# Pacing of the per-tile row gathers on the Pool queue in the edge-mask phase and the four-layer convolution phase

A Trainium2 kernel in raw Bass, reviewed for correctness before it was run.

## The reference

~~~python
import numpy as np
import jax
import jax.numpy as jnp
def _softmax(x, axis=-1):
    return jax.nn.softmax(x, axis=axis)
def _gelu(x):
    return jax.nn.gelu(x, approximate=True)
def _silu(x):
    return jax.nn.silu(x)
def _sigmoid(x):
    return jax.nn.sigmoid(x)
def _layernorm(x, axis=-1, eps=1e-05):
    m = jnp.mean(x, axis=axis, keepdims=True)
    v = jnp.var(x, axis=axis, keepdims=True)
    return (x - m) / jnp.sqrt(v + eps)
def _scatter_add(tgt, idx, src, axis=0):
    return tgt.at[idx].add(src)
def _segment_sum(src, seg, n):
    return jax.ops.segment_sum(src, seg, n)
kernel_name = 'mk_gnn_preln_d2_gnn_r16_c100aa'
def setup_inputs(seed: int=0):
    np.random.seed(seed)
    _w = jnp.asarray
    def _rec_inputs():
        import jax
        import jax.numpy as jnp
        _gk = jax.random.key(seed)
        x = -0.000202 + 1 * jax.random.normal(jax.random.fold_in(_gk, 1), (6250, 128), jnp.float32)
        src = jax.random.randint(jax.random.fold_in(_gk, 2), (200000,), 0, 6250, jnp.int32)
        dst = jax.random.randint(jax.random.fold_in(_gk, 3), (200000,), 0, 6250, jnp.int32)
        _o = jnp.argsort(dst, stable=True)
        src = src[_o]
        dst = dst[_o]
        return (x, src, dst)
    x, src, dst = _rec_inputs()
    def _L0_gnn_setup():
        import jax, jax.numpy as jnp
        import numpy as np
        N_NODES = 3125
        N_EDGES = 50000
        D_IN = 128
        D_OUT = 128
        key = jax.random.key(seed)
        ks = jax.random.split(key, 6)
        x = jax.random.normal(ks[0], (N_NODES, D_IN), dtype=jnp.float32)
        edge_index = jax.random.randint(ks[1], (2, N_EDGES), 0, N_NODES, dtype=jnp.int32)
        s1 = 1.0 / np.sqrt(2 * D_IN)
        s2 = 1.0 / np.sqrt(D_IN)
        W1 = jax.random.normal(ks[2], (2 * D_IN, D_IN), dtype=jnp.float32) * s1
        b1 = jnp.zeros((D_IN,), dtype=jnp.float32)
        W2 = jax.random.normal(ks[3], (D_IN, 1), dtype=jnp.float32) * s2
        b2 = jnp.zeros((1,), dtype=jnp.float32)
        Wl = jax.random.normal(ks[4], (D_IN, D_OUT), dtype=jnp.float32) * s2
        bl = jnp.zeros((D_OUT,), dtype=jnp.float32)
        return {'x': x, 'edge_index': edge_index, 'W1': W1, 'b1': b1, 'W2': W2, 'b2': b2, 'Wl': Wl, 'bl': bl}
    _L0_gnn_all = _L0_gnn_setup()
    _L0_gnn_in = {k: v for k, v in _L0_gnn_all.items() if k in ('W1', 'b1', 'W2', 'b2', 'Wl', 'bl')}
    del _L0_gnn_all
    def _L1_gnn_setup():
        import jax, jax.numpy as jnp
        import numpy as np
        N_NODES = 3125
        N_EDGES = 37500
        D_IN = 128
        D_HID = 128
        NUM_LAYERS = 4
        def _graph_conv(x, src, dst, W, b, R, num_nodes):
            agg = jax.ops.segment_max(x[src], dst, num_segments=num_nodes)
            agg = jnp.where(jnp.isneginf(agg), 0.0, agg)
            return agg @ W + b + x @ R
        key = jax.random.key(seed)
        ks = jax.random.split(key, 8)
        x = jax.random.normal(ks[0], (N_NODES, D_IN), dtype=jnp.float32)
        edge_index = jax.random.randint(ks[1], (2, N_EDGES), 0, N_NODES, dtype=jnp.int32)
        s = 0.05
        W1 = jax.random.normal(ks[2], (D_IN, D_HID), dtype=jnp.float32) * s
        b1 = jnp.zeros((D_HID,), dtype=jnp.float32)
        R1 = jax.random.normal(ks[3], (D_IN, D_HID), dtype=jnp.float32) * s
        W2 = jax.random.normal(ks[4], (D_HID, D_HID), dtype=jnp.float32) * s
        b2 = jnp.zeros((D_HID,), dtype=jnp.float32)
        R2 = jax.random.normal(ks[5], (D_HID, D_HID), dtype=jnp.float32) * s
        return {'x': x, 'edge_index': edge_index, 'W1': W1, 'b1': b1, 'R1': R1, 'W2': W2, 'b2': b2, 'R2': R2}
    _L1_gnn_all = _L1_gnn_setup()
    _L1_gnn_in = {k: v for k, v in _L1_gnn_all.items() if k in ('W1', 'b1', 'R1', 'W2', 'b2', 'R2')}
    del _L1_gnn_all
    return {'x': x, 'src': src, 'dst': dst, 'L0_gnn_W1': _L0_gnn_in['W1'], 'L0_gnn_b1': _L0_gnn_in['b1'], 'L0_gnn_W2': _L0_gnn_in['W2'], 'L0_gnn_b2': _L0_gnn_in['b2'], 'L0_gnn_Wl': _L0_gnn_in['Wl'], 'L0_gnn_bl': _L0_gnn_in['bl'], 'L1_gnn_W1': _L1_gnn_in['W1'], 'L1_gnn_b1': _L1_gnn_in['b1'], 'L1_gnn_R1': _L1_gnn_in['R1'], 'L1_gnn_W2': _L1_gnn_in['W2'], 'L1_gnn_b2': _L1_gnn_in['b2'], 'L1_gnn_R2': _L1_gnn_in['R2']}
def reference(x, src, dst, L0_gnn_W1, L0_gnn_b1, L0_gnn_W2, L0_gnn_b2, L0_gnn_Wl, L0_gnn_bl, L1_gnn_W1, L1_gnn_b1, L1_gnn_R1, L1_gnn_W2, L1_gnn_b2, L1_gnn_R2):
    import jax
    import jax.numpy as jnp
    def _L0_gnn_ref(x, edge_index, W1, b1, W2, b2, Wl, bl):
        import jax, jax.numpy as jnp
        import numpy as np
        N_NODES = 3125
        N_EDGES = 50000
        D_IN = 128
        D_OUT = 128
        row, col = (edge_index[0], edge_index[1])
        n, d = x.shape
        xc = x[row]
        xn = x[col]
        h = jax.nn.relu(xc @ W1[:d] + xn @ W1[d:] + b1)
        mask = jax.nn.sigmoid(h @ W2 + b2)[:, 0]
        seg_sum = jax.ops.segment_sum(mask, row, num_segments=n)
        w = mask / (seg_sum[row] + 1e-09)
        agg = jax.ops.segment_sum(w[:, None] * xn, row, num_segments=n)
        deg = jax.ops.segment_sum(jnp.ones_like(mask), row, num_segments=n)
        out_emb = jnp.where((deg > 0)[:, None], 0.5 * x + 0.5 * agg, x)
        return jax.nn.relu(out_emb @ Wl + bl)
    def _L1_gnn_ref(x, edge_index, W1, b1, R1, W2, b2, R2):
        import jax, jax.numpy as jnp
        import numpy as np
        N_NODES = 3125
        N_EDGES = 37500
        D_IN = 128
        D_HID = 128
        NUM_LAYERS = 4
        def _graph_conv(x, src, dst, W, b, R, num_nodes):
            agg = jax.ops.segment_max(x[src], dst, num_segments=num_nodes)
            agg = jnp.where(jnp.isneginf(agg), 0.0, agg)
            return agg @ W + b + x @ R
        src, dst = (edge_index[0], edge_index[1])
        n = x.shape[0]
        h = jax.nn.relu(_graph_conv(x, src, dst, W1, b1, R1, n))
        for _ in range(NUM_LAYERS - 1):
            h = jax.nn.relu(_graph_conv(h, src, dst, W2, b2, R2, n))
        return h
    edge_index = jnp.stack([src, dst])
    h = jnp.maximum(_layernorm(x, axis=-1), 0.0)
    x = x + _L0_gnn_ref(h, edge_index, L0_gnn_W1, L0_gnn_b1, L0_gnn_W2, L0_gnn_b2, L0_gnn_Wl, L0_gnn_bl)
    h = jnp.maximum(_layernorm(x, axis=-1), 0.0)
    x = x + _L1_gnn_ref(h, edge_index, L1_gnn_W1, L1_gnn_b1, L1_gnn_R1, L1_gnn_W2, L1_gnn_b2, L1_gnn_R2)
    return x
_drawn_inputs = setup_inputs
def setup_inputs(seed=0):
    import zlib
    import numpy as np
    out = dict(_drawn_inputs(seed))
    spreads = {'L0_gnn_b1': (0.0, 0.8),
     'L0_gnn_bl': (0.0, 0.1),
     'L1_gnn_b1': (0.0, 0.571),
     'L1_gnn_b2': (0.0, 0.1)}
    factors = {'L0_gnn_W1': 8.0, 'L0_gnn_W2': 8.0}
    for name, (base, spread) in spreads.items():
        noise = np.random.default_rng([zlib.crc32(name.encode()), seed]).standard_normal(out[name].shape)
        drawn = base * np.exp(spread * noise) if base else spread * noise
        out[name] = jnp.asarray(drawn.astype(out[name].dtype))
    for name, factor in factors.items():
        out[name] = (out[name] * factor).astype(out[name].dtype)
    return out
~~~

## The kernel before

This version passed the check below.

Parts that the change does not touch are left out, as marked.

~~~python
import numpy as np
from contextlib import ExitStack
import concourse.bass as bass
from concourse import mybir
from concourse.alu_op_type import AluOpType as ALU
F32 = mybir.dt.float32
BF16 = mybir.dt.bfloat16
I32 = mybir.dt.int32
U8 = mybir.dt.uint8
I16 = mybir.dt.int16
F8 = mybir.dt.float8e4
ACT = mybir.ActivationFunctionType
AX = mybir.AxisListType
P = 128
NODES = 6250
EDGES = 200000
D = 128
TILES = -(-NODES // P)
NODES_PAD = TILES * P
LAST_ROWS = NODES - (TILES - 1) * P
PAD_NODE = NODES_PAD - 1
SUB = 8
CHUNKS = 2 * SUB * -(-EDGES // (P * 2 * SUB))
EDGES_PAD = P * CHUNKS
SUBS = CHUNKS // SUB
FULL_PARTS = EDGES // CHUNKS
REST = EDGES - FULL_PARTS * CHUNKS
assert FULL_PARTS == P - 1 and REST > 0 and PAD_NODE >= NODES
GROUP = 4
BLOCK = 64
NEAR = 32
LTILES = TILES + 1
SLOTS_MAX = EDGES + GROUP + EDGES // P + (GROUP + 1) * TILES + 2 * BLOCK
ZERO_ROW = NODES_PAD
TABLE_ROWS = NODES_PAD + P
BUCKETS = P
HEAD, TAIL = 4, 3
PASS = HEAD + TAIL
PASSES = TILES // PASS
assert PASSES * PASS == TILES
INFO = 4
PICK_AT = INFO + NEAR
OWN_B_AT = PICK_AT + TILES
OWN_H_AT = OWN_B_AT + D
RECORD = OWN_H_AT + D
NO_CODE = (1 << 13) - 1
assert NO_CODE // P > TILES
PITCH_BITS = 13
PITCH = 1 << PITCH_BITS
assert PITCH > ZERO_ROW + BLOCK
SPARE_GROUP = SLOTS_MAX // GROUP + 1
SLOT_GROUPS = SPARE_GROUP + BLOCK // GROUP
NEAR_ROUNDS = NEAR // 8
PICK_ROUNDS = -(-TILES // 8)
CLEARS, EARLY_CLEARS, CLEARS_AHEAD = 4 * TILES, 80, 4
BANK = 512
RANGES = 7
RANGE = TILES // RANGES
RCOLS = RANGE * P
assert RANGE * RANGES == TILES and BANK < RCOLS <= 2 * BANK and RANGE == PASS
CAP_BY_RANK = ((25, 16, 15, 14) + (13,) * 2 + (12,) * 3 + (11,) * 4 + (10,) * 5 + (9,) * 6 + (8,) * 6 + (7,) * 5
# ... lines 62 to 65 left out
CAP = tuple(CAP_BY_RANK[rank_of_place(u)] for u in range(TILES))
CAP_ALL = sum(CAP)
FIRST = tuple(sum(CAP[0:u]) for u in range(TILES))
TINY = 1e-30
# ... lines 70 to 85 left out
def gnn(nc, x_in, src_in, dst_in, w1_in, b1_in, w2_in, b2_in, wl_in, bl_in,
        gw1_in, gb1_in, gr1_in, gw2_in, gb2_in, gr2_in, out):
    def dram(name, shape, dt=F32):
        return nc.dram_tensor(name, shape, dt).ap()
# ... lines 90 to 104 left out
    with ExitStack() as whole:
        def tensors(ctx, tag=""):
            def sb(name, shape, dt=F32):
                return ctx.enter_context(nc.sbuf_tensor(name + tag, shape, dt))
            def ps(name, shape, dt=F32):
                return ctx.enter_context(nc.psum_tensor(name + tag, shape, dt))
            def sem(name):
                return ctx.enter_context(nc.semaphore(name + tag))
# ... lines 113 to 146 left out
        G_OFF, N_BLOCKS, B_OFF, QUICK_OFF, BODIES, SLOW = (
# ... lines 148 to 298 left out
        HALVES = ((0, 0, HEAD), (1, HEAD, TAIL))
# ... lines 300 to 311 left out
        with nc.cleanup_on_exit(), ExitStack() as ctx:
# ... lines 313 to 438 left out
            def _(dve):
# ... lines 440 to 507 left out
                FIRST_WORK = (PICK_ROUNDS - 1) % 2
# ... lines 509 to 794 left out
        BLOCKS_MAX = TILES + EDGES // BLOCK + 1
# ... lines 796 to 872 left out
                        sp.wait_ge(block_laid, n + 2)
                        at_group = nc.s_assert_within(
                            first + b * (BLOCK // GROUP), 0, (SLOTS_MAX - BLOCK) // GROUP,
                            skip_runtime_bounds_check_because="SLOTS_MAX bounds all tiles' slots")
                        sp.dma_start(slots[:, bass.ds(at_group * GROUP, BLOCK)],
                                     laid[:, :]).then_inc(block_written, 16)
                        sp.dma_start(slot_tile[:, bass.ds(at_group, BLOCK // GROUP)],
                                     tile_ids[0:1, bass.ds(t, 1), :].squeeze(1)).then_inc(block_written, 16)
                with is_slow(sp):
                    sp.sem_inc(block_written, 1)
                    tile_loop(sp, body)
                    total = tile_value(sp, B_OFF, LTILES - 1, BLOCKS_MAX)
                    sp.wait_ge(block_written, total * 32 + 33)
                    turn(sp, turns)
        SELECTS = RANGES * TILES
        CHUNK = RANGE
        CHUNKS_OF = TILES // CHUNK
        AT_END = SELECTS
        def ring_places(tiles, ring, flows):
            places, recent, at = [], [], 0
            for n in range(tiles):
                size = CAP[n % TILES]
                if at + size > ring:
                    at = 0
                under = [m for m, first, end in recent if first < at + size and at < end]
                recent = [r for r in recent if not (r[1] < at + size and at < r[2])] + [(n, at, at + size)]
                places.append((at, max(under + [n - flows]) + 1))
                at += size
            return places
        def landed_counts(tiles, flows):
            sums, counts = [0] * flows, []
            for n in range(tiles):
                sums[n % flows] += 16 * CAP[n % TILES]
                counts.append(sums[n % flows])
            return counts
        def reduced_at(u, lag):
            n = -(-sum(CAP[0:u + 1]) * SELECTS // CAP_ALL) + lag
            return n if n < SELECTS - 1 else AT_END
        A_RING, A_FLOWS, A_LAG, A_BEHIND, A_PICKS = 38, 10, 5, 5, 6
        A_PLACES, A_LANDED = ring_places(TILES, A_RING, A_FLOWS), landed_counts(TILES, A_FLOWS)
        WEIGHED_AT = tuple(reduced_at(u, A_LAG) for u in range(TILES))
        VALUED_AT = tuple(at + 3 if at + 3 < SELECTS else AT_END for at in WEIGHED_AT)
        TURN_AT = (5, 10)
        COLS, A_HIDDEN = 4, 5
        WIDTH = P // COLS
        FOURS = TILES // COLS * COLS
        MASK_AT = ((1, 4, 6), (3, 7, 9))
        whole_mask = ExitStack()
        mask_r = whole_mask.enter_context(nc.sbuf_tensor("mask_r", [P, TILES, TILES], F32))
        with nc.cleanup_on_exit(), ExitStack() as ctx:
            sb, ps, _ = tensors(ctx)
            sem = nc.alloc_semaphore
            own_b = sb("a_own_b", [P, TILES + 1, D])
            minus_bt = sb("a_minus_bt", [P, NODES_PAD])
            source = [sb(f"a_source{e}", [P, CHUNK, D]) for e in range(2)]
            parts = sb("a_parts", [P, TILES, 3, D], BF16)
            pick_row = [sb(f"a_pick_row{e}", [P, RCOLS], BF16) for e in range(A_PICKS)]
            choice = [sb(f"a_choice{e}", [P, CHUNK, RCOLS], F8) for e in range(3)]
            hidden = [sb(f"a_hidden{e}", [P, RCOLS]) for e in range(A_HIDDEN)]
            mask_t = sb("a_mask_t", [P, RCOLS])
            ring = sb("a_ring", [P, A_RING, D])
            value = sb("a_value", [P, CAP_ALL])
            same = sb("a_same", [P, CAP_ALL + 1])
            inner = sb("a_inner", [P, CAP_ALL])
            run = sb("a_run", [P, CAP_ALL])
            to_node = sb("a_to_node", [P, CAP_ALL])
            spare = sb("a_spare", [P, CAP_ALL])
            cell = sb("a_cell", [P, CAP_ALL], I32)
            row_at = sb("a_row_at", [P, TILES], I32)
            far_rows = sb("a_far_rows", [P, GROUP, D])
            far_slots = sb("a_far_slots", [P, GROUP], I32)
            far_tile = sb("a_far_tile", [1, 1], I32)
            far_logit = sb("a_far_logit", [P, GROUP])
            far_value = sb("a_far_value", [P, GROUP])
            far_cell = sb("a_far_cell", [P, GROUP], I32)
            w2_col = sb("a_w2_col", [P, 2 * WIDTH - 1])
            minus_w2 = sb("a_minus_w2", [P, P])
            w2_row = sb("a_w2_row", [P, D])
            b2 = sb("a_b2", [P, 1])
            wide = [ps(f"a_wide{q}", [P, 2 * BANK]) for q in range(2)]
            logits = ps("a_logits", [P, 2 * BANK])
            turned = ps("a_turned", [P, HEAD, D])
            mask_turned = ps("a_mask_turned", [P, HEAD, P])
            w2_clear = sem("a_w2_clear")
            own_loaded = [sem(f"a_own_loaded{a}") for a in range(RANGES)]
            own_turned = sem("a_own_turned")
            bt_made = sem("a_bt_made")
            source_loaded = [sem(f"a_source_loaded{e}") for e in range(2)]
            rest_made = sem("a_rest_made")
            parts_made = sem("a_parts_made")
            pick_loaded = [sem(f"a_pick_loaded{e}") for e in range(A_PICKS)]
            choice_made = sem("a_choice_made")
            choice_used = sem("a_choice_used")
            choice_stored = [sem(f"a_choice_stored{e}") for e in range(3)]
            selected = sem("a_selected")
            taken = sem("a_taken")
            dotted = sem("a_dotted")
            masks_made = sem("a_masks_made")
            masks_turned = sem("a_masks_turned")
            masks_copied = sem("a_masks_copied")
            landed = [sem(f"a_landed{f}") for f in range(A_FLOWS)]
            rows_did = sem("a_rows_did")
            cells_did = sem("a_cells_did")
            logit_made = sem("a_logit_made")
            weight_made = sem("a_weight_made")
            value_made = sem("a_value_made")
            cells_stored = sem("a_cells_stored")
            slots_laid = sem("a_slots_laid")
            far_loaded = sem("a_far_loaded")
            far_gathered = [sem(f"a_far_gathered{e}") for e in range(2)]
            far_used = sem("a_far_used")
            far_did = sem("a_far_did")
            far_logits_made = sem("a_far_logits_made")
            far_weighed = sem("a_far_weighed")
            far_valued = sem("a_far_valued")
            far_added = [sem(f"a_far_added{e}") for e in range(2)]
            block = ctx.enter_context(nc.Block())
            @block.sync
            def _(sp):
                def load_source(c):
                    if c >= 2:
                        sp.wait_ge(parts_made, 3 * (c - 1))
                    sp.dma_start(source[c % 2][:, :, :],
                                 table_a[c * RCOLS:(c + 1) * RCOLS, :].rearrange("(t p) f -> p t f", p=P)
                                 ).then_inc(source_loaded[c % 2], 16)
                def store_choice(m):
                    a, c, e = m // CHUNKS_OF, m % CHUNKS_OF, m % 3
                    sp.wait_ge(choice_made, CHUNK * (m + 1))
                    sp.dma_start(chosen[a, :, c * CHUNK:(c + 1) * CHUNK, :],
                                 choice[e][:, :, :].bitcast(U8)).then_inc(choice_stored[e], 16)
                def lay_slots(t):
                    if t:
                        sp.wait_ge(slots_laid, 32 * t)
                    first = sp.value_load(tile_info[0:1, QUICK_OFF + t:QUICK_OFF + t + 1], min_val=0,
                                          max_val=SPARE_GROUP)
                    sp.dma_start(slots[:, bass.ds(first * GROUP, NEAR - CAP[t])], near[:, t, CAP[t]:NEAR]
                                 ).then_inc(slots_laid, 16)
                    sp.dma_start(slot_tile[:, bass.ds(first, BLOCK // GROUP)], tile_ids[0:1, t, :]
                                 ).then_inc(slots_laid, 16)
                def load_own(a):
                    sp.dma_start(own_b[:, a * RANGE:(a + 1) * RANGE, :], rows_by_rank[a, :, :, OWN_B_AT:OWN_H_AT]
                                 ).then_inc(own_loaded[a], 16)
                load_source(0)
                load_own(0)
                load_source(1)
                for a in range(1, RANGES):
                    load_own(a)
                sp.wait_ge(w2_clear, 1)
                sp.dma_start(w2_col[:, WIDTH - 1:WIDTH], w2_in).then_inc(w_loaded, 16)
                sp.dma_start(w2_row[:, :], bc(w2_in.rearrange("k o -> o k"), [P, D])).then_inc(w_loaded, 16)
                sp.dma_start(b2[:, :], bc(b2_in.rearrange("(o n) -> o n", o=1), [P, 1])).then_inc(w_loaded, 16)
                for m in range(RANGES * CHUNKS_OF):
                    if m + 2 < CHUNKS_OF:
                        load_source(m + 2)
                    store_choice(m)
                    if m < TILES:
                        lay_slots(m)
                bodies = bodies_of(sp)
                sp.wait_ge(slots_laid, 32 * TILES)
                with sp.Fori(0, bodies) as j:
                    sp.wait_ge(far_used, j + 1)
                    turn(sp, turns)
                    sp.dma_start(far_slots[:, :], slots[:, bass.ds(j * GROUP, GROUP)]).then_inc(far_loaded, 16)
                    sp.dma_start(far_tile[:, :], slot_tile[:, bass.ds(j, 1)]).then_inc(far_loaded, 16)
                for e in range(3):
                    sp.wait_ge(choice_stored[e], len(range(e, RANGES * CHUNKS_OF, 3)) * 16)
            @block.gpsimd
            def _(pool):
                def gather_tile(u):
                    at, after = A_PLACES[u]
                    if after > 0:
                        pool.wait_ge(logit_made, after)
                    for j in range(CAP[u]):
                        pool.indirect_dma_start(ring[:, at + j, :], None, table_a,
                                                bass.IndirectOffsetOnAxis(near[:, u, j:j + 1], 0)
                                                ).then_inc(landed[u % A_FLOWS], 16)
                def store_tile(u):
                    pool.wait_ge(value_made, u + 1)
                    for j in range(FIRST[u], FIRST[u] + CAP[u]):
                        pool.indirect_dma_start(mask_cells, bass.IndirectOffsetOnAxis(cell[:, j:j + 1], 0),
                                                value[:, j:j + 1], None).then_inc(cells_stored, 16)
                for u in range(TILES + A_BEHIND):
                    if u < TILES:
                        gather_tile(u)
                    if u >= A_BEHIND:
                        store_tile(u - A_BEHIND)
                bodies = bodies_of(pool)
                pool.sem_inc(far_used, 1)
                with pool.Fori(0, bodies) as j:
                    pool.wait_ge(far_loaded, j * 32 + 32)
                    turn(pool, turns)
                    for s in range(GROUP):
                        pool.indirect_dma_start(far_rows[:, s, :], None, table_a,
                                                bass.IndirectOffsetOnAxis(far_slots[:, s:s + 1], 0)
                                                ).then_inc(far_gathered[s % 2], 16)
                    pool.wait_ge(far_valued, j + 1)
                    pool.wait_ge(cells_stored, CAP_ALL * 16)
                    turn(pool, turns)
                    for s in range(GROUP):
                        pool.indirect_dma_start(mask_cells, bass.IndirectOffsetOnAxis(far_cell[:, s:s + 1], 0),
                                                far_value[:, s:s + 1], None, compute_op=ALU.add
                                                ).then_inc(far_added[s % 2], 16)
                        pool.wait_ge(far_added[s % 2], j * 32 + (16 + s // 2 * 16))
                        turn(pool, turns)
                    pool.sem_inc(far_used, 1)
            @block.scalar
            def _(act):
                def load_pick(n):
                    a, s, e = n // TILES, n % TILES, n % A_PICKS
                    if n >= A_PICKS:
                        act.wait_ge(choice_made, n - A_PICKS + 1)
                    act.dma_start(pick_row[e][:, :], bc(picks[s:s + 1, a * RCOLS:(a + 1) * RCOLS], [P, RCOLS])
                                  ).then_inc(pick_loaded[e], 16)
                def convert(c, m):
                    if m == 0:
                        act.wait_ge(source_loaded[c % 2], (c // 2 + 1) * 16)
                    else:
                        act.wait_ge(rest_made, 2 * c + m)
                    act.copy(parts[:, c * CHUNK:(c + 1) * CHUNK, m, :], source[c % 2][:, :, :]).then_inc(parts_made, 1)
                def negate_own(a, h, first, count):
                    u = a * RANGE + first
                    act.wait_ge(own_turned, 2 * a + h + 1)
                    act.mul(minus_bt[:, u * P:(u + count) * P], turned[:, 0:count, :].rearrange("p c m -> p (c m)"),
                            -1.0).then_inc(bt_made, 1)
                def make_masks(a):
                    act.wait_ge(dotted, (a + 1) * TILES)
                    if a:
                        act.wait_ge(masks_turned, 2 * a)
                    act.activation(mask_t[:, :], logits[:, 0:RCOLS], ACT.Sigmoid, bias=b2[:, :]).then_inc(masks_made, 1)
                def weigh_tile(u):
                    mine = slice(FIRST[u], FIRST[u] + CAP[u])
                    act.wait_ge(logit_made, u + 1)
                    act.activation(value[:, mine], value[:, mine], ACT.Sigmoid, bias=b2[:, :]
                                   ).then_inc(weight_made, 1)
                for n in range(A_PICKS):
                    load_pick(n)
                for half in HALVES:
                    negate_own(0, *half)
# ... lines 1111 to 1357 left out
        BLOCKS = SELECTS
        M_RING = 8
        SCALED = 6
        AHEAD = 4
        FIN_AT = (3, 5, 8, 14)
        ROWS_AT = 24
        ROWS_STORED = 16 * RANGE
        PILED = tuple(u for u in range(TILES) if u % 3 != 2)
        STRAIGHT = tuple(u for u in range(TILES) if u not in PILED)
# ... lines 1367 to 1609 left out
                own.wait()
                for k in range(BLOCKS + AHEAD):
                    if k < BLOCKS:
                        heat(k)
                        weigh_rest(k)
                    done = k - AHEAD
                    if done < 0:
                        continue
                    cb, u = done // TILES, done % TILES
                    if u in PILED:
                        heap(done)
                    if cb and u == FIN_AT[1]:
                        embed(cb - 1)
                    if cb and u == FIN_AT[3]:
                        join(cb - 1)
                    if cb == RANGES - 1 and u == TILES // 2 - 2:
                        wait_stored(dve, last, (RANGES - 1) // 2)
                        dve.memset(x[last][:, RANGE - 1, :], 0.0).then_inc(x_clear, 1)
                embed(RANGES - 1)
                join(RANGES - 1)
        whole_mask.close()
        LAYERS = 4
        RING = 56
        FLOWS = 10
        LAG = 5
        STEP = 4
        OWN_AT = (TILES - 10, TILES - 6)
        FAR_TILES = 4
        FAR_AT = TILES + 3
        PLACES, LANDED = ring_places(LAYERS * TILES, RING, FLOWS), landed_counts(LAYERS * TILES, FLOWS)
        REDUCED_AT = tuple(reduced_at(u, LAG) for u in range(TILES))
        def halved_sizes(size):
            sizes = []
            while size > 1:
                sizes.append(size)
                size -= size // 2
            return tuple(sizes)
        HALVED = tuple(halved_sizes(CAP[u]) for u in range(TILES))
        def halved_at():
            places, end = [], 0
            for u in range(TILES):
                first = REDUCED_AT[u]
                mine = [first + step for step in range(len(HALVED[u]))]
                mine[-1] = max(mine[-1], end)
                end = mine[-1]
                places.append(tuple(n if n < SELECTS - 1 else AT_END for n in mine))
            return tuple(places)
        HALVED_AT = halved_at()
        STAGED_AT = tuple(HALVED_AT[a * RANGE + RANGE - 1][-1] for a in range(RANGES))
        assert all(at + 4 * STEP < (a + 1) * TILES + OWN_AT[0] for a, at in enumerate(STAGED_AT[0:RANGES - 1]))
        assert REDUCED_AT[FAR_TILES - 1] <= FAR_AT < STAGED_AT[0]
        assert sum(CAP[0:FAR_TILES]) <= RING and REDUCED_AT[RANGES * RANGE - TAIL - 1] <= AT_END
        assert all(at + 5 * STEP < SELECTS for at in STAGED_AT[0:RANGES - 1]) and STAGED_AT[RANGES - 1] == AT_END
        with ExitStack() as ctx:
            sb, ps, sem = tensors(ctx)
            far = sb("c_far", [P, TILES + 1, D])
            even = sb("c_even", [P, RCOLS])
            odd = sb("c_odd", [P, RCOLS])
            best_t = sb("c_best_t", [P, RCOLS])
            h_t = sb("c_h_t", [P, NODES_PAD])
            ring = sb("c_ring", [P, RING, D])
            staged = [sb(f"c_staged{e}", [P, RANGE, D]) for e in range(2)]
            new = [sb(f"c_new{e}", [P, RANGE, D]) for e in range(2)]
            own_rows = [sb(f"c_own_rows{e}", [P, RANGE, D]) for e in range(2)]
            source = [sb(f"c_source{e}", [P, CHUNK, D]) for e in range(2)]
            parts = sb("c_parts", [P, TILES, 3, D], BF16)
            choice = [sb(f"c_choice{e}", [P, CHUNK, RCOLS], F8) for e in range(3)]
            far_rows = sb("c_far_rows", [P, GROUP, D])
            far_slots = sb("c_far_slots", [P, GROUP], I32)
            far_tile = sb("c_far_tile", [1, 1], I32)
            pairs = sb("c_pairs", [P, 2, D])
            best = sb("c_best", [P, D])
            w = [sb(f"c_w{m}", [P, D]) for m in range(2)]
            r = [sb(f"c_r{m}", [P, D]) for m in range(2)]
            b = [sb(f"c_b{m}", [P, 1]) for m in range(2)]
            wide = [ps(f"c_wide{q}", [P, 2 * BANK]) for q in range(3)]
            turned = ps("c_turned", [P, HEAD, D])
            product = ps("c_product", [P, HEAD, D])
            own_loaded = [sem(f"c_own_loaded{e}") for e in range(2)]
            own_turned = sem("c_own_turned")
            own_copied = sem("c_own_copied")
            far_loaded = [sem(f"c_far_loaded{m}") for m in range(LAYERS)]
            far_gathered = [[sem(f"c_far_gathered{m}_{e}") for e in range(2)] for m in range(LAYERS)]
            far_used = sem("c_far_used")
            far_did = sem("c_far_did")
            choice_loaded = [sem(f"c_choice_loaded{e}") for e in range(3)]
            choice_used = sem("c_choice_used")
            source_loaded = [sem(f"c_source_loaded{e}") for e in range(2)]
            rest_made = sem("c_rest_made")
            parts_made = sem("c_parts_made")
            selected = sem("c_selected")
            taken = sem("c_taken")
            merged = sem("c_merged")
            landed = [sem(f"c_landed{f}") for f in range(FLOWS)]
            reduced = sem("c_reduced")
            halved = sem("c_halved")
            staged_made = sem("c_staged_made")
            staged_turned = sem("c_staged_turned")
            best_made = sem("c_best_made")
            product_made = sem("c_product_made")
            h_made = sem("c_h_made")
            back_turned = sem("c_back_turned")
            new_made = sem("c_new_made")
            stored = [sem(f"c_stored{e}") for e in range(2)]
            block = ctx.enter_context(nc.Block())
            def range_no(layer, a):
                return layer * RANGES + a
            def stored_count(no):
                return (no // 2 + 1) * RANGE * 16
            def wait_table(eng, layer):
                if layer:
                    last = range_no(layer, 0) - 1
                    eng.wait_ge(stored[last % 2], stored_count(last))
                    eng.wait_ge(stored[1 - last % 2], stored_count(last - 1))
            def over_layers(visit):
                for layer in range(LAYERS):
                    visit(layer)
            @block.sync
            def _(sp):
                for m, (wi, ri, bi) in enumerate(((gw1_in, gr1_in, gb1_in), (gw2_in, gr2_in, gb2_in))):
                    sp.dma_start(w[m][:, :], wi).then_inc(w_loaded, 16)
                    sp.dma_start(r[m][:, :], ri).then_inc(w_loaded, 16)
                    sp.dma_start(b[m][:, :], bi.rearrange("(k o) -> k o", o=1)).then_inc(w_loaded, 16)
                bodies = bodies_of(sp)
                def load_choice(n):
                    a, c, e = n // CHUNKS_OF % RANGES, n % CHUNKS_OF, n % 3
                    if n >= 3:
                        sp.wait_ge(choice_used, n - 2)
                    sp.dma_start(choice[e][:, :, :].bitcast(U8),
                                 chosen[a, :, c * CHUNK:(c + 1) * CHUNK, :]).then_inc(choice_loaded[e], 16)
                def load_far(layer):
                    with sp.Fori(0, bodies) as j:
                        sp.wait_ge(far_used, bodies * layer + j + 1)
                        turn(sp, turns)
                        sp.dma_start(far_slots[:, :], slots[:, bass.ds(j * GROUP, GROUP)]).then_inc(far_loaded[layer], 16)
                        sp.dma_start(far_tile[:, :], slot_tile[:, bass.ds(j, 1)]).then_inc(far_loaded[layer], 16)
                def load_source(layer, c):
                    i = layer * CHUNKS_OF + c
                    if i >= 2:
                        sp.wait_ge(parts_made, 3 * (i - 1))
                    sp.dma_start(source[i % 2][:, :, :],
                                 table1[layer % 2][c * CHUNK * P:(c + 1) * CHUNK * P, :].rearrange(
                                     "(t p) f -> p t f", p=P)).then_inc(source_loaded[i % 2], 16)
                def load_own(layer, a):
                    no, first = (a, D) if layer == 0 else (RANGES + a, 0)
                    if layer == 0 and a >= 2:
                        sp.wait_ge(own_turned, 2 * (a - 1))
                    if layer:
                        sp.wait_ge(own_turned, 2 * RANGES)
                        if a >= 2:
                            sp.wait_ge(new_made, 2 * (range_no(layer, a) - 1))
                    sp.dma_start(own_rows[no % 2][:, :, :], xh_by_rank[a, :, :, first:first + D]
                                 ).then_inc(own_loaded[no % 2], 16)
                for layer in range(LAYERS):
                    first = layer * RANGES * CHUNKS_OF
                    for c in range(3):
                        load_choice(first + c)
                    wait_table(sp, layer)
                    load_source(layer, 0)
                    load_source(layer, 1)
                    if layer in (0, LAYERS - 1):
                        load_own(layer, 0)
                        load_own(layer, 1)
                    for c in range(3, RANGES * CHUNKS_OF):
                        if c - 1 < CHUNKS_OF:
                            load_source(layer, c - 1)
                        for a in range(2, RANGES):
                            if layer == 0 and c == (a - 1) * CHUNKS_OF + 3:
                                load_own(layer, a)
                            if layer == LAYERS - 1 and c == a * CHUNKS_OF + 3:
                                load_own(layer, a)
                        load_choice(first + c)
                        if c == CHUNKS_OF:
                            load_far(layer)
            @block.gpsimd
            def _(pool):
                def node_of(u):
                    return bass.IndirectOffsetOnAxis(row_info[:, u, 2:3], 0)
                def gather_tile(layer, u):
                    n = layer * TILES + u
                    at, after = PLACES[n]
                    if after > 0:
                        pool.wait_ge(reduced, after)
                    for j in range(CAP[u]):
                        pool.indirect_dma_start(ring[:, at + j, :], None, table1[layer % 2],
                                                bass.IndirectOffsetOnAxis(near[:, u, j:j + 1], 0)
                                                ).then_inc(landed[n % FLOWS], 16)
                def store(layer, a):
                    no = range_no(layer, a)
                    for h, first, count in HALVES:
                        pool.wait_ge(new_made, 2 * no + h + 1)
                        for c in range(first, first + count):
                            u = a * RANGE + c
                            if layer < LAYERS - 1:
                                pool.indirect_dma_start(table1[1 - layer % 2], node_of(u), new[no % 2][:, c, :], None
                                                        ).then_inc(stored[no % 2], 16)
                            else:
                                pool.indirect_dma_start(out, node_of(u), new[no % 2][:, c, :], None,
                                                        bounds_check=NODES - 1, oob_is_err=False
                                                        ).then_inc(stored[no % 2], 16)
                bodies = bodies_of(pool)
                def gather_far(layer):
                    with pool.Fori(0, bodies) as j:
                        pool.wait_ge(far_loaded[layer], j * 32 + 32)
                        pool.wait_ge(far_used, bodies * layer + j + 1)
                        turn(pool, turns)
                        for s in range(GROUP):
                            pool.indirect_dma_start(far_rows[:, s, :], None, table1[layer % 2],
                                                    bass.IndirectOffsetOnAxis(far_slots[:, s:s + 1], 0)
                                                    ).then_inc(far_gathered[layer][s % 2], 16)
                for layer in range(LAYERS):
                    wait_table(pool, layer)
                    for a in range(RANGES):
                        for c in range(RANGE):
                            u = a * RANGE + c
                            gather_tile(layer, u)
                            if c == RANGE // 2 and a:
                                store(layer, a - 1)
                            if u == FAR_TILES - 1:
                                gather_far(layer)
                    store(layer, RANGES - 1)
                wait_table(pool, LAYERS)
            @block.scalar
            def _(act):
                def convert(layer, c, m):
                    i = layer * CHUNKS_OF + c
                    if m == 0:
                        act.wait_ge(source_loaded[i % 2], (i // 2 + 1) * 16)
                    else:
                        act.wait_ge(rest_made, 2 * i + m)
                    act.copy(parts[:, c * CHUNK:(c + 1) * CHUNK, m, :], source[i % 2][:, :, :]).then_inc(parts_made, 1)
                def copy_own(i):
                    a, (h, first, count) = i // 2, HALVES[i % 2]
                    u = a * RANGE + first
                    act.wait_ge(own_turned, i + 1)
                    act.copy(h_t[:, u * P:(u + count) * P],
                             (turned, product)[h][:, 0:count, :].rearrange("p c m -> p (c m)")
                             ).then_inc(own_copied, 1)
                def activate(layer, a, h, first, count):
                    no = range_no(layer, a)
                    u = a * RANGE + first
                    act.wait_ge(product_made, 2 * no + h + 1)
                    act.activation(h_t[:, u * P:(u + count) * P],
                                   product[:, 0:count, :].rearrange("p c m -> p (c m)"), ACT.Relu,
                                   bias=b[int(layer > 0)][:, :]).then_inc(h_made, 1)
                def copy_back(layer, a, h, first, count):
                    no = range_no(layer, a)
                    act.wait_ge(back_turned, 2 * no + h + 1)
                    if no >= 2:
# ... lines 1859 to 2106 left out
_INS = ["x", "src", "dst", "L0_gnn_W1", "L0_gnn_b1", "L0_gnn_W2", "L0_gnn_b2", "L0_gnn_Wl", "L0_gnn_bl",
        "L1_gnn_W1", "L1_gnn_b1", "L1_gnn_R1", "L1_gnn_W2", "L1_gnn_b2", "L1_gnn_R2"]
def kernel(**inputs):
# ... lines 2110 to 2113 left out
    for name in _INS:
        a = np.ascontiguousarray(inputs[name])
        arrays[f"in_{name}"] = a
        args.append(nc.dram_tensor(f"in_{name}", a.shape, mybir.dt.from_np(a.dtype), kind="ExternalInput").ap())
    args.append(nc.dram_tensor("out_x", (NODES, D), F32, kind="ExternalOutput").ap())
# ... lines 2119 to 2121 left out
~~~

## The change

The gathers of near rows are issued back to back on the Pool queue, one indirect DMA per slot. The change puts a short Pool instruction, a memset of a small scratch tile, after each gather, so that descriptor generation is spaced out and other traffic gets a turn. The scratch tile `breath` and the counter `breathed` belong only to this pacing. The data path, the slot order and the existing semaphores stay as they were.

~~~diff
--- before.py
+++ after.py
@@ -930,8 +930,9 @@
             choice = [sb(f"a_choice{e}", [P, CHUNK, RCOLS], F8) for e in range(3)]
             hidden = [sb(f"a_hidden{e}", [P, RCOLS]) for e in range(A_HIDDEN)]
             mask_t = sb("a_mask_t", [P, RCOLS])
             ring = sb("a_ring", [P, A_RING, D])
+            breath = sb("a_breath", [P, 64])
             value = sb("a_value", [P, CAP_ALL])
             same = sb("a_same", [P, CAP_ALL + 1])
             inner = sb("a_inner", [P, CAP_ALL])
             run = sb("a_run", [P, CAP_ALL])
@@ -970,8 +971,9 @@
             masks_made = sem("a_masks_made")
             masks_turned = sem("a_masks_turned")
             masks_copied = sem("a_masks_copied")
             landed = [sem(f"a_landed{f}") for f in range(A_FLOWS)]
+            breathed = sem("a_breathed")
             rows_did = sem("a_rows_did")
             cells_did = sem("a_cells_did")
             logit_made = sem("a_logit_made")
             weight_made = sem("a_weight_made")
@@ -1045,8 +1047,9 @@
                     for j in range(CAP[u]):
                         pool.indirect_dma_start(ring[:, at + j, :], None, table_a,
                                                 bass.IndirectOffsetOnAxis(near[:, u, j:j + 1], 0)
                                                 ).then_inc(landed[u % A_FLOWS], 16)
+                        pool.memset(breath[:, :], 0.0).then_inc(breathed, 1)
                 def store_tile(u):
                     pool.wait_ge(value_made, u + 1)
                     for j in range(FIRST[u], FIRST[u] + CAP[u]):
                         pool.indirect_dma_start(mask_cells, bass.IndirectOffsetOnAxis(cell[:, j:j + 1], 0),
@@ -1667,8 +1670,9 @@
             odd = sb("c_odd", [P, RCOLS])
             best_t = sb("c_best_t", [P, RCOLS])
             h_t = sb("c_h_t", [P, NODES_PAD])
             ring = sb("c_ring", [P, RING, D])
+            breath = sb("c_breath", [P, 64])
             staged = [sb(f"c_staged{e}", [P, RANGE, D]) for e in range(2)]
             new = [sb(f"c_new{e}", [P, RANGE, D]) for e in range(2)]
             own_rows = [sb(f"c_own_rows{e}", [P, RANGE, D]) for e in range(2)]
             source = [sb(f"c_source{e}", [P, CHUNK, D]) for e in range(2)]
@@ -1700,8 +1704,9 @@
             selected = sem("c_selected")
             taken = sem("c_taken")
             merged = sem("c_merged")
             landed = [sem(f"c_landed{f}") for f in range(FLOWS)]
+            breathed = sem("c_breathed")
             reduced = sem("c_reduced")
             halved = sem("c_halved")
             staged_made = sem("c_staged_made")
             staged_turned = sem("c_staged_turned")
@@ -1793,8 +1798,9 @@
                     for j in range(CAP[u]):
                         pool.indirect_dma_start(ring[:, at + j, :], None, table1[layer % 2],
                                                 bass.IndirectOffsetOnAxis(near[:, u, j:j + 1], 0)
                                                 ).then_inc(landed[n % FLOWS], 16)
+                        pool.memset(breath[:, :], 0.0).then_inc(breathed, 1)
                 def store(layer, a):
                     no = range_no(layer, a)
                     for h, first, count in HALVES:
                         pool.wait_ge(new_made, 2 * no + h + 1)
~~~

## The check

The check is the build for the chip, then a run in the instruction-level simulator with its race detector on. The run must end, and the outputs must be finite and agree with the reference within bounds. The ways it can end:

A. it passes
B. a data race: two accesses to the same memory (SBUF, PSUM or DRAM) that nothing orders, a PSUM bank conflict among them
C. a semaphore race: a wait that different increments can meet, or an increment or clear that is not ordered with a wait and can change what the wait sees
D. deadlock or hang: instructions wait on each other for ever, whether the build finds the cycle, the simulator stops, or the run times out
E. NaN or inf turns up in an output or on the way
F. wrong values: finite, but they differ from the reference by more than the check allows
G. a read of memory that was never written or still holds another tile's data, or an access out of bounds
H. the build refuses the kernel: no space, an operand or instruction that the hardware rules do not allow, or a check of the builder such as low-precision accumulation
I. the chip stops the program with an error

## The review, before the run

**What is added.** Each of the two phases gets one SBUF tile `breath` of `[P, 64]` fp32, one semaphore `breathed`, and one instruction in `gather_tile`: `pool.memset(breath[:, :], 0.0).then_inc(breathed, 1)`. No instruction reads `breath`, and no instruction waits on `breathed`.

**Values.** The gathers keep their destination `ring[:, at + j, :]`, their index `near[:, u, j:j + 1]` and their increment `landed[u % A_FLOWS]` or `landed[n % FLOWS]`. `breath` is its own allocation beside `ring`, live for the whole phase, so it aliases no live tile. Nothing numeric changes, and no unwritten byte is read.

**Existing counts.** `landed`, `logit_made`, `reduced`, `cells_stored` and `stored` keep the same increments. The memset adds to none of them, so `landed_counts` and `ring_places` still hold.

**Semaphore range.** `breathed` gains one per slot. That is `CAP_ALL` in the first phase, roughly 440 with the omitted end of the table estimated, and `4 * CAP_ALL` in the layers. `cells_stored` already reaches `CAP_ALL * 16`, so the range is safe.

**Semaphore number.** The first phase holds about 58 semaphores and gains one. The core has 256, of which some are reserved.

**Semaphore clear.** The mask phase sits in `nc.cleanup_on_exit()`, and the last increments of `breathed` are never waited for. The final `pool.sem_inc(far_used, 1)` is already an increment past the last wait in the same block. The memsets are engine instructions, however, so they rely on the block's end draining Pool. No wait exists that a stray increment could satisfy early.

**Deadlock.** The memset has no wait. Pool still reaches `pool.wait_ge(logit_made, after)`, `pool.wait_ge(value_made, u + 1)` and `pool.wait_ge(reduced, after)` in the same order. Its only effect is delay, and no consumer depends on time. The far loops are untouched.

**Legality.** Pool writes SBUF here, not PSUM. The tile has 128 partitions and a dense fp32 row of 256 bytes.

**Space.** The new tile costs 256 bytes per partition.
- In the mask phase the larger tiles are `parts` 37632, `own_b` 25600, `minus_bt` 25088, `ring` 19456, `choice` 18816, `hidden` 17920, `pick_row` 10752, `mask_r` 9604, `source` 7168 and `mask_t` 3584. The seven `CAP_ALL` rows add about 12300.
- With the small tiles this is near 191.5 KB. `near` and the other persistent tiles come on top of this.
- The Trainium skill's SBUF page gives about 208 KiB usable, or 212992 bytes. The omitted persistent tiles keep this from being exact, so how much is free stays open.
- The layer phase sums to about 181 KB plus the persistent tiles and has more room.

**Place of least trust.** Consecutive memsets write the same 256 bytes per partition with no wait between them. The only order is Pool program order.
- The visible design orders its other reuses with semaphores. For example, `mask_t` is rewritten only after `act.wait_ge(masks_turned, 2 * a)`.
- The Trainium skill's GPSIMD page says consecutive Pool instructions are not a barrier between cores. The hazard it names is a read of partitions that a different core wrote.
- Here core k rewrites its own 16 partitions in its own order, and no read exists. On the chip this write after write is harmless.
- A race detector that demands a wait for every same-engine overlap would report the second memset of tile 0. One that takes in-order writes of one engine as ordered would not.
- The accumulating matmuls do not settle this, since the matmul engine may be treated specially.

Each memset already increments a counter, so a wait on it would have closed the question. Harmless same-engine overwrites of identical patterns are the weaker reason to expect a report, so a pass is somewhat more likely.

A 0.52, B 0.31, C 0.04, D 0.02, E 0.01, F 0.01, G 0.01, H 0.07, I 0.01

Forecast: A

## The result

The version failed with a data race.

~~~text
RaceCondition: Single-core race (core 0)
WRITE(a_breath) without proper synchronization with prior op WRITE(a_breath) which is Pool instruction #110, but this WRITE is only synchronized with Pool instructions through #108.
Prior Instruction I-7520 :  PL Memset out=[dt.float32@a_breath_set:[[64, 128], [1, 64]]] mode=Const constant=0  update:S[a_breathed]++1
Current Instruction I-7524 :  PL Memset out=[dt.float32@a_breath_set:[[64, 128], [1, 64]]] mode=Const constant=0  update:S[a_breathed]++1
~~~

## The repair

A later version passed the same check. Against the failing version:

~~~diff
--- before.py
+++ after.py
@@ -1042,18 +1042,20 @@
             def _(pool):
                 def gather_tile(u):
                     at, after = A_PLACES[u]
                     if after > 0:
                         pool.wait_ge(logit_made, after)
                     for j in range(CAP[u]):
                         pool.indirect_dma_start(ring[:, at + j, :], None, table_a,
                                                 bass.IndirectOffsetOnAxis(near[:, u, j:j + 1], 0)
                                                 ).then_inc(landed[u % A_FLOWS], 16)
+                        if FIRST[u] + j:
+                            pool.wait_ge(breathed, FIRST[u] + j)
                         pool.memset(breath[:, :], 0.0).then_inc(breathed, 1)
                 def store_tile(u):
                     pool.wait_ge(value_made, u + 1)
                     for j in range(FIRST[u], FIRST[u] + CAP[u]):
                         pool.indirect_dma_start(mask_cells, bass.IndirectOffsetOnAxis(cell[:, j:j + 1], 0),
                                                 value[:, j:j + 1], None).then_inc(cells_stored, 16)
                 for u in range(TILES + A_BEHIND):
                     if u < TILES:
                         gather_tile(u)
@@ -1793,18 +1795,21 @@
                 def gather_tile(layer, u):
                     n = layer * TILES + u
                     at, after = PLACES[n]
                     if after > 0:
                         pool.wait_ge(reduced, after)
                     for j in range(CAP[u]):
                         pool.indirect_dma_start(ring[:, at + j, :], None, table1[layer % 2],
                                                 bass.IndirectOffsetOnAxis(near[:, u, j:j + 1], 0)
                                                 ).then_inc(landed[n % FLOWS], 16)
+                        before = layer * CAP_ALL + FIRST[u] + j
+                        if before:
+                            pool.wait_ge(breathed, before)
                         pool.memset(breath[:, :], 0.0).then_inc(breathed, 1)
                 def store(layer, a):
                     no = range_no(layer, a)
                     for h, first, count in HALVES:
                         pool.wait_ge(new_made, 2 * no + h + 1)
                         for c in range(first, first + count):
                             u = a * RANGE + c
                             if layer < LAYERS - 1:
                                 pool.indirect_dma_start(table1[1 - layer % 2], node_of(u), new[no % 2][:, c, :], None
~~~

## Which parts matter

Each of these was run through the same check:

- only the part of the repair at lines 1051 to 1051 (from `pool.memset(breath[:, :], 0.0).then_inc(breathed, 1)`) of the failing version: failed with a data race ("RaceCondition: Single-core race (core 0) / WRITE(c_breath) without proper synchronization with prior op WRITE(c_breath) which is Pool instruction #1800, but this WRITE is only synchronized with Pool instructions through #1798. / Prior Instruction I-27555 :  PL Memset out=[dt.float32@c_breath_set:[[64, 128], [1, 64]]] mode=Const constant=0  update:S[c_breathed]++1")
- only the part of the repair at lines 1802 to 1802 (from `pool.memset(breath[:, :], 0.0).then_inc(breathed, 1)`) of the failing version: failed with a data race, as before

## Why

The fault is the added line `pool.memset(breath[:, :], 0.0).then_inc(breathed, 1)`, which stands in both `gather_tile` functions. Each phase allocates one scratch tile, `breath = sb("a_breath", [P, 64])` and `breath = sb("c_breath", [P, 64])`. Every memset of a phase therefore writes the same bytes.

In the loop `for j in range(CAP[u])`, the memset of one trip is followed by the next trip's `pool.indirect_dma_start(...)` and then by the next memset. No wait stands between the two memsets. Each memset adds one to `breathed`, but no line of the failing version waits on it, so no wait shows that an earlier memset has finished. The waits in `gather_tile` (`pool.wait_ge(logit_made, after)` and `pool.wait_ge(reduced, after)`) stand before the `j` loop, and they count other engines' work. Only Pool's program order separates the two writes, and the detector does not count that as order.

The message says exactly this. The prior operation and the current one are both `Memset` with output `a_breath_set`. The prior one is Pool instruction #110, and the current write is synchronized only through #108. The later `c_breath` message has the same shape, with #1800 against #1798.

The repair places a wait directly before each memset except a phase's first, for the number of memsets that phase has already issued.

- **Mask phase.** `FIRST[u]` is `sum(CAP[0:u])`, and the tiles are gathered in order with `CAP[u]` memsets each. `FIRST[u] + j` is then the number of memsets before this one, and `pool.wait_ge(breathed, FIRST[u] + j)` holds until all of them have finished.
- **Layer phase.** Each layer issues `CAP_ALL` memsets and the semaphore runs on through the layers, so the count is `layer * CAP_ALL + FIRST[u] + j`. The loops `for a in range(RANGES)` and `for c in range(RANGE)` visit `u = a * RANGE + c` in rising order, so the count fits.

The wait cannot block for ever, because every increment it needs comes from an earlier instruction on the same queue. The guards `if FIRST[u] + j:` and `if before:` only leave out a wait for zero. The kernel without those guards was not run.

The runs of parts show that both waits are needed. With only the mask-phase wait, the check reports the same race on `c_breath`. With only the layer-phase wait, it fails as before. So the same fault stood twice, and the failing version's report named only the mask-phase one. No line of the repair is unrelated.

The repair adds real order between the writes and does not hide them from the detector. The values were never in doubt, since both writes store 0.0 and nothing reads the tile.

The evidence does not show which instruction #108 is or what synchronizes with it. It also does not show what the added waits do to the intended pacing. Giving neighbouring memsets different scratch tiles was not run. The version before the change, which has no such memset, passed.

## On a chip

Nothing shown suggests harm on a chip: each memset writes the same 0.0 over the same partitions, and no instruction reads `breath`. The Trainium skill's GPSIMD page says that consecutive Pool instructions are not a barrier between cores, but the hazard it names is a read of partitions that another core wrote, and each core here rewrites its own 16. This rests on the code and that page; no chip run is shown.

## The review in hindsight

The review named the exact cause and chose another letter. It wrote "Consecutive memsets write the same 256 bytes per partition with no wait between them. The only order is Pool program order." It then gave B 0.31 and forecast A.

The step that went wrong is "Harmless same-engine overwrites of identical patterns are the weaker reason to expect a report, so a pass is somewhat more likely." It assumed that the detector weighs harm, or takes in-order writes of one engine as ordered. No printed line supported either assumption. The check asks whether two accesses to the same memory are ordered, and the review had just shown that nothing waits on `breathed`.

The code it quoted as contrast, `act.wait_ge(masks_turned, 2 * a)` before `mask_t` is rewritten, comes from a version that passed. It showed a reuse with a wait in front, while the new line had none. The page it cited, on Pool instructions not being a barrier, does not say what the detector accepts. Its argument that the overwrite is harmless on the chip answers a different question from the check's.

The rest of the review agrees with the outcome: space, legality, values and the existing counts gave no trouble in the repaired version, which keeps the tiles and the memsets.

## What to carry to other kernels

When a change adds a dummy, pacing or scratch instruction, treat its output like any other buffer: before a second write to the same bytes, look for a wait or an explicit drain that shows the first has finished, even on the same Pool, Vector or Scalar engine and with the same value. An increment that nobody waits on orders nothing. Check every copy of the added line, since the report named one race while a second copy of the fault stood in another phase. Judge harm on the chip and acceptance by the race detector as two separate questions.
